# A change to a kernel

A Trainium2 kernel in Tile. Each change is traced through the code before it is run; then its result is given, and at the end why.

## The inputs

The reference program's inputs, by name, type and shape:

~~~text
L0_attn_hidden_states: float32 [1, 2048, 512]
L0_attn_in_proj_w: float32 [512, 2576]
L0_attn_conv_w: float32 [1536, 4]
L0_attn_conv_b: float32 [1536]
L0_attn_dt_bias: float32 [16]
L0_attn_A_log: float32 [16]
L0_attn_D: float32 [16]
L0_attn_norm_w: float32 [1024]
L0_attn_out_proj_w: float32 [1024, 512]
L0_attn_ln1_w: float32 [512]
L0_attn_ln2_w: float32 [512]
L0_attn_gate_w: float32 [512, 2048]
L0_attn_up_w: float32 [512, 2048]
L0_attn_down_w: float32 [2048, 512]
L0_ffn_Wr: float32 [512, 8]
L0_ffn_Wg: float32 [8, 512, 352]
L0_ffn_Wu: float32 [8, 512, 352]
L0_ffn_Wd: float32 [8, 352, 512]
~~~

## The kernel

This version passes the check below. Lines that stand in the diff are not repeated here, as marked.

~~~python
from contextlib import ExitStack
import concourse.bass as bass
import concourse.tile as tile
from concourse import mybir
from concourse._compat import with_exitstack
from concourse.masks import make_identity
F32 = mybir.dt.float32
I32 = mybir.dt.int32
AF = mybir.ActivationFunctionType
ALU = mybir.AluOpType
AX = mybir.AxisListType
PSUM = bass.MemoryType.PSUM
P = 128
T = 2048
D = 512
NK = D // P
NT = T // P
DI = 1024
NH = 16
HD = 64
TB = 256
NCH = TB // P
NB = T // TB
# ... lines 24 to 34 stand in the diff
@with_exitstack
def mamba_mlp_moe(ctx, tc, x, w_in, w_out, w_gate, w_up, w_down, par, wr, wg, wu, wd, out):
    nc = tc.nc
    def bc(ap, axis, n):
        ap = ap.unsqueeze(axis)
        shape = list(ap.shape)
# ... lines 41 to 54 stand in the diff
    w_c = pwin.tile([P, NK, DI], F32, name="w_c")
    w_z = pwin.tile([P, NK, DI], F32, name="w_z")
    w_dt = pwin.tile([P, NK, NH], F32, name="w_dt")
    w_o = pwo.tile([P, 8, D], F32, name="w_o")
    wr_sb = const.tile([P, NK, NE], F32, name="wr_sb")
    for t in range(NCH):
        load_x(t)
    nc.sync.dma_start(out=params, in_=par)
    w_in_k = w_in.rearrange("(k p) n -> p k n", p=P)
    nc.sync.dma_start(out=w_dt, in_=w_in_k[:, :, 2560:2576])
    nc.sync.dma_start(out=w_xb, in_=w_in_k[:, :, 0:512])
    for t in range(NCH, 2 * NCH):
        load_x(t)
    for g in range(2):
        nc.sync.dma_start(
            out=w_c[:, :, g * 512 : (g + 1) * 512], in_=w_in_k[:, :, 512 + g * 512 : 1024 + g * 512]
        )
    for g in range(2):
        nc.sync.dma_start(
# ... lines 74 to 81 stand in the diff
    ones = const.tile([P, P], F32, name="ones")
    nc.gpsimd.memset(ones, 1.0)
    tri = const.tile([P, P], F32, name="tri")
    nc.gpsimd.affine_select(
        out=tri, in_=ones, pattern=[[1, P]], compare_op=ALU.is_ge, fill=0.0, base=0, channel_multiplier=-1
    )
    late = const.tile([P, P], F32, name="late")
    nc.gpsimd.affine_select(
        out=late, in_=ones, pattern=[[-1, P]], compare_op=ALU.is_gt, fill=0.0, base=0, channel_multiplier=1
    )
    eps = const.tile([P, 1], F32, name="eps")
    nc.gpsimd.memset(eps, EPS)
    rank_i = const.tile([P, NE], I32, name="rank_i")
    nc.gpsimd.iota(rank_i, pattern=[[-1, NE]], base=NE, channel_multiplier=0)
    rank = const.tile([P, NE], F32, name="rank")
# ... lines 97 to 105 stand in the diff
    mv = const.tile([P, NT, 2], F32, name="mv")
    rstd = const.tile([P, NT], F32, name="rstd")
    rboth = const.tile([P, NT], F32, name="rboth")
# ... lines 109 to 120 stand in the diff
    ps_sg = psa_stack.enter_context(tc.tile_pool(name="ps_sg", bufs=2, space=PSUM))
    ps_y = psa_stack.enter_context(tc.tile_pool(name="ps_y", bufs=2, space=PSUM))
    ps_st = psa_stack.enter_context(tc.tile_pool(name="ps_st", bufs=1, space=PSUM))
# ... lines 124 to 130 stand in the diff
        nc.vector.tensor_tensor(ms, ms, rstd[:, lo:hi], ALU.mult)
        rsqrt_eps(rboth[:, lo:hi], ms)
        nc.vector.tensor_tensor(rboth[:, lo:hi], rboth[:, lo:hi], rstd[:, lo:hi], ALU.mult)
    def transposed(src, dst, weight=None):
        pt = ps_tr.tile([P, NK, P], F32, name="pt", tag="tr")
        for k in range(NK):
            nc.tensor.transpose(pt[:, k, :], src[:, k * P : (k + 1) * P], ident)
        if weight is None:
            nc.scalar.copy(dst, pt)
        else:
            nc.vector.tensor_tensor(dst, pt, bc(weight, 2, P), ALU.mult)
    def prepare(b):
        scales(b)
        hT = wa.tile([P, NK, TB], F32, name=f"hT{b}", tag="hT")
        for j in range(NCH):
            t = b * NCH + j
            hn = wa.tile([P, D], F32, name=f"hn{t}", tag="tok", bufs=3)
            nc.vector.tensor_scalar(
                hn, res[t], mv[:, t, 0:1], rboth[:, t : t + 1], ALU.subtract, ALU.mult
            )
            transposed(hn, hT[:, :, j * P : (j + 1) * P], params[:, C_L1 : C_L1 + NK])
        pdt = ps_tr.tile([P, NCH, NH], F32, name=f"pdt{b}", tag="tr")
        for j in range(NCH):
            for k in range(NK):
                nc.tensor.matmul(
                    pdt[:, j, :], hT[:, k, j * P : (j + 1) * P], w_dt[:, k, :],
                    start=(k == 0), stop=(k == NK - 1),
                )
        def small(name, bufs=2):
            return wa.tile([P, NCH, NH], F32, name=f"{name}{b}", tag=name, bufs=bufs)
        v, u, s, s2, acc = (small(n, 1) for n in ("v", "u", "s", "s2", "acc"))
        dt = small("dt")
        nc.vector.tensor_tensor(v, pdt, bc(params[:, C_DTB : C_DTB + NH], 1, NCH), ALU.add)
        nc.vector.scalar_tensor_tensor(u, v, -1.0, v, ALU.mult, ALU.min)
        nc.scalar.activation(u, u, AF.Exp)
        nc.vector.tensor_scalar_add(s, u, 2.0)
        nc.vector.reciprocal(s, s)
        nc.vector.tensor_tensor(s, s, u, ALU.mult)
        nc.vector.tensor_tensor(s2, s, s, ALU.mult)
        nc.vector.tensor_scalar_mul(acc, s2, 1.0 / 17.0)
        for c in (15.0, 13.0, 11.0, 9.0, 7.0, 5.0, 3.0):
            nc.vector.scalar_tensor_tensor(acc, acc, 1.0 / c, s2, ALU.add, ALU.mult)
        nc.vector.scalar_tensor_tensor(acc, acc, 1.0, s, ALU.add, ALU.mult)
        nc.vector.tensor_scalar_max(dt, v, 0.0)
        nc.vector.scalar_tensor_tensor(dt, acc, 2.0, dt, ALU.mult, ALU.add)
        dA = small("dA")
        nc.vector.tensor_tensor(dA, dt, bc(a_neg, 1, NCH), ALU.mult)
        n = NCH * NH
        pc = ps_tr.tile([P, P], F32, name=f"pc{b}", tag="tr")
        nc.tensor.matmul(pc[:n], dA.rearrange("p j h -> p (j h)"), tri, start=True, stop=True)
        rows = wa.tile([n, 2, P], F32, name=f"rows{b}", tag="rows", bufs=1)
        nc.vector.tensor_copy(rows[:, 0, :], pc[:n])
        nc.scalar.activation(rows[:, 1, :], pc[:n], AF.Exp)
        rows_d = scratch.tile([2, n, P], F32, name=f"rowsd{b}", tag="rowsd", bufs=NB)
        nc.sync.dma_start(out=rows_d.rearrange("a n q -> n a q"), in_=rows)
        pn = ps_tr.tile([P, NCH, NH], F32, name=f"pn{b}", tag="tr")
        nc.tensor.transpose(pn.rearrange("p j h -> p (j h)"), rows[:, 0, :], ident[:n, :n])
        ncum = small("ncum")
        nc.vector.tensor_scalar_mul(ncum, pn, -1.0)
        dtdec = small("dtdec")
        psum = ps_tr.tile([P, 2, NCH, NH], F32, name=f"psum{b}", tag="tr")
        nc.tensor.matmul(psum[:, 0], late, dA, start=True, stop=True)
        nc.tensor.matmul(psum[:, 1], ones, dA, start=True, stop=True)
        nc.scalar.activation(dtdec, psum[:, 0], AF.Exp)
        nc.vector.tensor_tensor(dtdec, dtdec, dt, ALU.mult)
        cd = wa.tile([P, NCH, 2, 4], F32, name=f"cd{b}", tag="cd")
        for half in range(2):
            part = slice(half * HD, (half + 1) * HD)
            tot = psum[part, 1].rearrange("p j (g h i) -> p j g h i", g=2, h=2)
            nc.scalar.activation(cd[part], tot[:, :, :, half, :], AF.Exp)
        return hT, dt, ncum, dtdec, cd, rows_d
    def spread(b, j, rows_d):
        t = b * NCH + j
        heads = rows_d[:, j * NH : (j + 1) * NH, :]
        cum = wa.tile([P, NH, P], F32, name=f"cum{t}", tag="cum")
        nc.sync.dma_start(out=cum, in_=bc(heads[0], 0, P))
        nc.gpsimd.affine_select(
            out=cum, in_=cum, pattern=[[0, NH], [1, P]], compare_op=ALU.is_ge, fill=-3.0e38,
            base=0, channel_multiplier=-1,
        )
        ec = None
        if t:
            ec = wa.tile([P, 2, 4, P], F32, name=f"ec{t}", tag="ec")
            for g in range(4):
                part = slice(g % 2 * HD, (g % 2 + 1) * HD)
                nc.sync.dma_start(out=ec[part, g // 2], in_=bc(heads[1, 4 * g : 4 * g + 4], 0, HD))
        return cum, ec
    def project(b, hT):
        xb = wa.tile([P, 4, TB], F32, name=f"xb{b}", tag="xb")
        cs = [wa.tile([P, 4, TB], F32, name=f"cs{b}_{g}", tag="cs", bufs=3) for g in range(2)]
        for pair in range(6):
            pm = ps_mm.tile([P, 2, TB], F32, name=f"pm{b}_{pair}", tag="mm")
            for m in range(2):
                ct = 2 * pair + m
                w, at = (w_xb, ct) if ct < 4 else (w_c, ct - 4)
                for k in range(NK):
                    nc.tensor.matmul(
                        pm[:, m, :], w[:, k, at * P : (at + 1) * P], hT[:, k, :],
                        start=(k == 0), stop=(k == NK - 1),
                    )
            pre = wa.tile([P, 2, TB + 3], F32, name=f"pre{b}_{pair}", tag="pre")
            hl = halo[:, 2 * pair : 2 * pair + 2, :]
            nc.scalar.copy(pre[:, :, 3:], pm)
            nc.gpsimd.tensor_copy(pre[:, :, 0:3], hl)
            nc.gpsimd.tensor_copy(hl, pre[:, :, TB : TB + 3])
            for m in range(2):
                ct = 2 * pair + m
                cw = params[:, C_CW + 4 * ct : C_CW + 4 * ct + 4]
                ca = wa.tile([P, TB], F32, name=f"ca{b}_{ct}", tag="ca")
                nc.vector.tensor_scalar_mul(ca, pre[:, m, 0:TB], cw[:, 0:1])
                for k in range(1, 4):
                    nc.vector.scalar_tensor_tensor(
                        ca, pre[:, m, k : k + TB], cw[:, k : k + 1], ca, ALU.mult, ALU.add
                    )
                dst = xb[:, ct, :] if ct < 4 else cs[(ct - 4) // 4][:, ct % 4, :]
                nc.scalar.activation(dst, ca, AF.Silu, bias=params[:, C_CB + ct : C_CB + ct + 1])
        zs = wa.tile([P, 8, TB], F32, name=f"zs{b}", tag="zs", bufs=1)
        for pair in range(4):
            pm = ps_mm.tile([P, 2, TB], F32, name=f"pz{b}_{pair}", tag="mm")
            for m in range(2):
                at = 2 * pair + m
                for k in range(NK):
                    nc.tensor.matmul(
                        pm[:, m, :], w_z[:, k, at * P : (at + 1) * P], hT[:, k, :],
                        start=(k == 0), stop=(k == NK - 1),
                    )
            nc.scalar.activation(zs[:, 2 * pair : 2 * pair + 2, :], pm, AF.Silu)
        return xb, cs, zs
    state = None
    def chunk(b, j, dt, ncum, dtdec, cd, cum, ec, xb, cs, zs):
        nonlocal state
        t = b * NCH + j
        tok = slice(j * P, (j + 1) * P)
        halves = [slice(half * HD, (half + 1) * HD) for half in range(2)]
        sdt = sdiag[t % 2]
        pt = ps_tr.tile([P, 4, P], F32, name=f"ptx{t}", tag="tr")
        for m in range(4):
            nc.tensor.transpose(pt[:, m, :], xb[:, m, tok], ident)
        xbt = wa.tile([P, 2, 4, HD], F32, name=f"xbt{t}", tag="xbt")
        nc.scalar.copy(xbt.rearrange("p a g d -> p (a g d)"), pt.rearrange("p a q -> p (a q)"))
        if t < NT - 1:
            xd = wa.tile([P, 4, 4, HD], F32, name=f"xd{t}", tag="xd", bufs=1)
            nc.vector.tensor_tensor(
                xd, bc(xbt[:, 0], 2, 4),
                bc(dtdec[:, j, :].rearrange("p (g i) -> p g i", g=4), 3, HD), ALU.mult,
            )
            pst = ps_st.tile([P, 2, 4, HD], F32, name=f"pst{t}", tag="st")
            for g in range(4):
                nc.tensor.matmul(pst[halves[g % 2], g // 2], xbt[:, 1, g, :], xd[:, g], start=True, stop=True)
        y = wa.tile([P, 8, P], F32, name=f"y{t}", tag="y")
        for gp in range(2):
            if t:
                nc.gpsimd.tensor_tensor(ec[:, gp], ec[:, gp], cs[gp][:, :, tok], ALU.mult)
            psc = [ps_sg.tile([P, 4, P], F32, name=f"psc{t}_{gp}_{half}", tag="sg") for half in range(2)]
            for half in range(2):
                rows = halves[half]
                nc.tensor.matmul(psc[half], xb[rows, 2 + gp, tok], cs[gp][rows, :, tok], start=True, stop=True)
            py = ps_y.tile([P, 4, P], F32, name=f"py{t}_{gp}", tag="y")
            if t:
                for i in range(4):
                    nc.tensor.matmul(
                        py[:, i, :], sdt[:, gp, i, :], ec[:, gp, i, :], start=(i == 0), stop=False,
                        skip_group_check=True,
                    )
            lts = []
            for half in range(2):
                g = 2 * gp + half
                lt = wa.tile([P, 4, P], F32, name=f"lt{t}_{g}", tag="lt", bufs=3)
                for i in range(4):
                    h = 4 * g + i
                    nc.scalar.activation(lt[:, i, :], cum[:, h, :], AF.Exp, bias=ncum[:, j, h : h + 1])
                for i in range(4):
                    h = 4 * g + i
                    nc.vector.scalar_tensor_tensor(
                        lt[:, i, :], lt[:, i, :], dt[:, j, h : h + 1], psc[half][:, i, :], ALU.mult, ALU.mult
                    )
                lts.append(lt)
            for half in range(2):
                nc.tensor.matmul(
                    py[halves[half]], xbt[:, 0, 2 * gp + half, :], lts[half], start=not t, stop=True,
                    skip_group_check=True,
                )
            for i in range(4):
                at = C_D + 4 * gp + i
                nc.vector.scalar_tensor_tensor(
                    y[:, 4 * gp + i, :], xb[:, gp, tok], params[:, at : at + 1], py[:, i, :], ALU.mult, ALU.add
                )
            yg = y[:, 4 * gp : 4 * gp + 4, :]
            nc.vector.tensor_tensor(yg, yg, zs[:, 4 * gp : 4 * gp + 4, tok], ALU.mult)
        if t < NT - 1:
            new = wa.tile([P, 2, 4, HD], F32, name=f"state{t}", tag="state")
            flat = new.rearrange("p g i d -> p (g i) d")
            if t:
                nc.gpsimd.tensor_tensor(
                    flat, state.rearrange("p g i d -> p (g i) d"),
                    bc(cd[:, j].rearrange("p g i -> p (g i)"), 2, HD), ALU.mult,
                )
                nc.vector.tensor_tensor(new, new, pst, ALU.add)
            else:
                nc.vector.tensor_copy(new, pst)
            state = new
            nxt = sdiag[(t + 1) % 2]
            for half in range(2):
                nc.scalar.copy(nxt[halves[half], :, :, half * HD : (half + 1) * HD], new[halves[half]])
        sq = wa.tile([P, 8, P], F32, name=f"sq{t}", tag="sq", bufs=1)
        nc.scalar.activation(sq[:, 0:4, :], y[:, 0:4, :], AF.Square)
        nc.scalar.activation(sq[:, 4:8, :], y[:, 4:8, :], AF.Square)
        for n in (4, 2, 1):
            nc.gpsimd.tensor_tensor(sq[:, 0:n, :], sq[:, 0:n, :], sq[:, n : 2 * n, :], ALU.add)
        pms = ps_tr.tile([P, 1], F32, name=f"pms{t}", tag="tr")
        nc.tensor.matmul(pms, sq[:, 0, :], ones[:, 0:1], start=True, stop=True)
        ry = wa.tile([P, 1], F32, name=f"ry{t}", tag="ry")
        rsqrt_eps(ry, pms, scale=1.0 / DI)
        po = ps_mm.tile([P, D], F32, name=f"po{t}", tag="mm")
        for m in range(8):
            nc.tensor.matmul(po, y[:, m, :], w_o[:, m, :], start=(m == 0), stop=(m == 7))
        h = wa.tile([P, D], F32, name=f"h{t}", tag="tok", bufs=3)
# ... lines 348 to 353 stand in the diff
        r2 = wa.tile([P, 1], F32, name=f"r2{t}", tag="r2")
        rsqrt_eps(r2, m2, scale=1.0 / D)
        nc.vector.tensor_scalar_mul(h2, h, r2)
        h2T = wa.tile([P, NK, P], F32, name=f"h2T{t}", tag="h2T", bufs=1)
        transposed(h2, h2T, params[:, C_L2 : C_L2 + NK])
        fb, off = divmod(t * P, FB)
# ... lines 360 to 457 stand in the diff
            nc.vector.tensor_tensor(tmp, src, bc(mx, 2, NE), ALU.is_equal)
# ... lines 459 to 508 stand in the diff
    from concourse.bass_utils import run_bass_kernel_spmd
    a = {k.split("_", 1)[1]: np.asarray(v) for k, v in inputs.items()}
    a = {k.removeprefix("attn_").removeprefix("ffn_"): v for k, v in a.items()}
    def paired(v, axis):
        v = np.moveaxis(v, axis, 0)
        rest = v.shape[1:]
        v = v.reshape(2, 2, 4, -1, *rest).swapaxes(1, 2).reshape(-1, *rest)
        return np.moveaxis(v, 0, axis)
    def columns(v):
        return v.reshape(-1, P).T
    w = a["in_proj_w"]
    w_in = np.concatenate(
        [w[:, DI : DI + 512], paired(w[:, DI + 512 : 2 * DI + 512], 1), paired(w[:, :DI], 1), w[:, 2 * DI + 512 :]],
        axis=1,
    )
    cw = np.concatenate([a["conv_w"][:512], paired(a["conv_w"][512:], 0)])
    cb = np.concatenate([a["conv_b"][:512], paired(a["conv_b"][512:], 0)])
    par = np.concatenate(
        [
            cw.reshape(12, P, 4).transpose(1, 0, 2).reshape(P, 48),
            columns(cb),
            columns(paired(a["norm_w"], 0)),
            columns(paired(np.repeat(a["D"], HD), 0)),
            columns(a["ln1_w"]),
            columns(a["ln2_w"]),
            np.broadcast_to(a["dt_bias"], (P, NH)),
            np.broadcast_to(a["A_log"], (P, NH)),
        ],
        axis=1,
    )
    ins = {
        "x": a["hidden_states"].reshape(T, D),
        "w_in": w_in,
        "w_out": paired(a["out_proj_w"], 0),
        "w_gate": a["gate_w"],
        "w_up": a["up_w"],
        "w_down": a["down_w"],
        "par": par,
        "wr": a["Wr"],
        "wg": a["Wg"],
        "wu": a["Wu"],
        "wd": a["Wd"],
    }
    nc = bacc.Bacc("TRN2", target_bir_lowering=False, num_devices=1)
    arrays, aps = {}, []
    for name, v in ins.items():
# ... lines 555 to 562 stand in the diff
~~~

## The check

Each version is built for the chip and then run in the instruction-level simulator with its race detector on. The run must end, and the outputs must be finite and agree with the reference within bounds. A version can fail by a data race, a semaphore race, a deadlock, NaN or inf, wrong values, a read of memory that it has not written, or a refusal by the build. The simulator fills memory that was never written with NaN and refuses most reads of bytes that still belong to an earlier tile. Tile gives a tile its slot at its first write; tiles of one tag take their slots in the order in which the code first writes them, while other ready work may be reordered; a deadlock over slots is found when the kernel is built.

## Change 1, to the kernel above

~~~diff
--- before.py
+++ after.py
@@ -24,11 +24,13 @@
 FB = 512
 NFB = T // FB
 DFF = 2048
-FC = 512
+FC = 128
 NFC = DFF // FC
 NE = 8
 EI = 352
 ET = [(0, 128), (128, 128), (256, 96)]
+NS = (2 * T + NE * (P - 1)) // P
+EW = NK * 2 * EI + len(ET) * D
 EPS = 1e-5
 C_CW, C_CB, C_NW, C_D, C_L1, C_L2, C_DTB, C_AL = 0, 48, 60, 68, 76, 80, 84, 100
 NPAR = 116
@@ -41,14 +43,15 @@
         shape[axis] = n
         return ap.to_broadcast(shape)
     const = ctx.enter_context(tc.tile_pool(name="const", bufs=1))
-    resp = ctx.enter_context(tc.tile_pool(name="resp", bufs=1))
     scratch = ctx.enter_context(tc.tile_pool(name="scratch", bufs=1, space=bass.MemoryType.DRAM))
-    res = [resp.tile([P, D], F32, name=f"res{t}", tag=f"res{t}") for t in range(NT)]
     pa_stack = ctx.enter_context(ExitStack())
+    xp = pa_stack.enter_context(tc.tile_pool(name="xp", bufs=8))
     pwo = pa_stack.enter_context(tc.tile_pool(name="pwo", bufs=1))
     win_stack = pa_stack.enter_context(ExitStack())
     pwin = win_stack.enter_context(tc.tile_pool(name="pwin", bufs=1, side="right"))
+    res = [None] * NT
     def load_x(t):
+        res[t] = xp.tile([P, D], F32, name=f"x{t}", tag="x")
         nc.sync.dma_start(out=res[t], in_=x[t * P : (t + 1) * P, :])
     params = const.tile([P, NPAR], F32, name="params")
     w_xb = pwin.tile([P, NK, 512], F32, name="w_xb")
@@ -74,8 +77,6 @@
             out=w_z[:, :, g * 512 : (g + 1) * 512], in_=w_in_k[:, :, 1536 + g * 512 : 2048 + g * 512]
         )
     nc.sync.dma_start(out=w_o, in_=w_out.rearrange("(t p) n -> p t n", p=P))
-    for t in range(2 * NCH, NT):
-        load_x(t)
     nc.sync.dma_start(out=wr_sb, in_=wr.rearrange("(k p) e -> p k e", p=P))
     ident = const.tile([P, P], F32, name="ident")
     make_identity(nc, ident)
@@ -97,9 +98,17 @@
     nc.vector.tensor_copy(rank, rank_i)
     halo = const.tile([P, 12, 3], F32, name="halo")
     nc.vector.memset(halo, 0.0)
-    sdiag = [const.tile([P, 2, 4, P], F32, name=f"sdiag{n}") for n in range(2)]
-    for sd in sdiag:
-        nc.gpsimd.memset(sd, 0.0)
+    count = const.tile([P, P], F32, name="count")
+    nc.gpsimd.iota(count, pattern=[[1, P]], base=0, channel_multiplier=0, allow_small_or_imprecise_dtypes=True)
+    count_hi = const.tile([P, P // NE], F32, name="count_hi")
+    nc.vector.tensor_scalar_mul(count_hi, count[:, 0 : P // NE], float(P))
+    place = const.tile([P, NT], F32, name="place")
+    nc.gpsimd.iota(place, pattern=[[P, NT]], base=1, channel_multiplier=1, allow_small_or_imprecise_dtypes=True)
+    upto = const.tile([P, NE, NE], F32, name="upto")
+    nc.gpsimd.affine_select(
+        out=upto, in_=ones[:, : NE * NE].rearrange("p (e f) -> p e f", e=NE), pattern=[[1, NE], [-1, NE]],
+        compare_op=ALU.is_ge, fill=0.0, base=0, channel_multiplier=0,
+    )
     a_neg = const.tile([P, NH], F32, name="a_neg")
     nc.scalar.activation(a_neg, params[:, C_AL : C_AL + NH], AF.Exp)
     nc.vector.tensor_scalar_mul(a_neg, a_neg, -1.0)
@@ -109,12 +118,17 @@
     def rsqrt_eps(dst, src, scale=1.0):
         nc.scalar.activation(dst, src, AF.Sqrt, bias=eps, scale=scale)
         nc.vector.reciprocal(dst, dst)
-    def stats(pool, t, dst):
-        st = pool.tile([P, 6], F32, name=f"bn{t}", tag="bn")
-        nc.vector.bn_stats(out=st, in_=res[t])
+    def stats(pool, src, dst):
+        st = pool.tile([P, 6], F32, name="bn", tag="bn")
+        nc.vector.bn_stats(out=st, in_=src)
         nc.vector.bn_aggr(out=dst, in_=st)
     h2d = [scratch.tile([P, NK, FB], F32, name=f"h2d{fb}", tag=f"h2d{fb}") for fb in range(NFB)]
+    resd = [scratch.tile([P, D], F32, name=f"resd{t}", tag=f"resd{t}") for t in range(NT)]
+    xnd = scratch.tile([T + P, D], F32, name="xnd", tag="xnd")
     wa = pa_stack.enter_context(tc.tile_pool(name="wa", bufs=2))
+    sdiag = [wa.tile([P, 2, 4, P], F32, name=f"sdiag{n}", tag=f"sdiag{n}", bufs=1) for n in range(2)]
+    for sd in sdiag:
+        nc.gpsimd.memset(sd, 0.0)
     psa_stack = pa_stack.enter_context(ExitStack())
     ps_mm = psa_stack.enter_context(tc.tile_pool(name="ps_mm", bufs=2, space=PSUM))
     ps_tr = psa_stack.enter_context(tc.tile_pool(name="ps_tr", bufs=1, space=PSUM))
@@ -124,7 +138,7 @@
     def scales(b):
         lo, hi = b * NCH, (b + 1) * NCH
         for t in range(lo, hi):
-            stats(wa, t, mv[:, t, :])
+            stats(wa, res[t], mv[:, t, :])
         rsqrt_eps(rstd[:, lo:hi], mv[:, lo:hi, 1])
         ms = wa.tile([P, NCH], F32, name=f"ms{lo}", tag="ms")
         nc.vector.tensor_tensor(ms, mv[:, lo:hi, 1], rstd[:, lo:hi], ALU.mult)
@@ -348,6 +362,7 @@
         nc.vector.tensor_scalar(h, res[t], mv[:, t, 0:1], rstd[:, t : t + 1], ALU.subtract, ALU.mult)
         nc.vector.scalar_tensor_tensor(h, po, ry, h, ALU.mult, ALU.add)
         nc.gpsimd.tensor_tensor(res[t], res[t], h, ALU.add)
+        nc.scalar.dma_start(out=resd[t], in_=res[t])
         h2 = wa.tile([P, D], F32, name=f"h2{t}", tag="tok", bufs=3)
         m2 = wa.tile([P, 1], F32, name=f"m2{t}", tag="m2")
         nc.scalar.activation(h2, h, AF.Square, accum_out=m2)
@@ -360,98 +375,89 @@
         nc.sync.dma_start(out=h2d[fb][:, :, off : off + P], in_=h2T)
     for m in range(8):
         nc.gpsimd.tensor_scalar_mul(w_o[:, m, :], w_o[:, m, :], params[:, C_NW + m : C_NW + m + 1])
-    wgu_stack = ctx.enter_context(ExitStack())
     def load_mlp(pool, c):
-        g = pool.tile([P, NK, FC], F32, name=f"mg{c}", tag="mg")
-        u = pool.tile([P, NK, FC], F32, name=f"mu{c}", tag="mu")
-        d = pool.tile([P, FC // P, D], F32, name=f"md{c}", tag="md", bufs=1)
+        g = pool.tile([P, NK, FC], F32, name="mg", tag="mg")
+        u = pool.tile([P, NK, FC], F32, name="mu", tag="mu")
+        d = pool.tile([P, D], F32, name="md", tag="md")
         cols = slice(c * FC, (c + 1) * FC)
         nc.sync.dma_start(out=g, in_=w_gate[:, cols].rearrange("(k p) n -> p k n", p=P))
         nc.sync.dma_start(out=u, in_=w_up[:, cols].rearrange("(k p) n -> p k n", p=P))
-        nc.sync.dma_start(out=d, in_=w_down[cols, :].rearrange("(k p) n -> p k n", p=P))
+        nc.sync.dma_start(out=d, in_=w_down[cols, :])
         return g, u, d
     ready = prepare(0)
     near = [spread(0, j, ready[-1]) for j in range(NCH)]
     for b in range(NB):
         hT, dt, ncum, dtdec, cd, _ = ready
         got = project(b, hT)
+        for t in range((b + 2) * NCH, min((b + 3) * NCH, NT)):
+            load_x(t)
         if b + 1 < NB:
             ready = prepare(b + 1)
         else:
             win_stack.close()
-            pmlp = wgu_stack.enter_context(tc.tile_pool(name="pmlp", bufs=2, side="right"))
+            pmlp = ctx.enter_context(tc.tile_pool(name="pmlp", bufs=2, side="right"))
             mlp_w = load_mlp(pmlp, 0)
         for j in range(NCH):
             chunk(b, j, dt, ncum, dtdec, cd, *near[j], *got)
             if b + 1 < NB:
                 near[j] = spread(b + 1, j, ready[-1])
     pa_stack.close()
-    xtp = ctx.enter_context(tc.tile_pool(name="xtp", bufs=NFB))
-    h2T = [xtp.tile([P, NK, FB], F32, name=f"h2T{fb}", tag="xT") for fb in range(NFB)]
-    for fb in range(NFB):
-        nc.scalar.dma_start(out=h2T[fb], in_=h2d[fb])
-    pw = ctx.enter_context(tc.tile_pool(name="pw", bufs=2))
-    wk = ctx.enter_context(tc.tile_pool(name="wk", bufs=2))
+    wk = ctx.enter_context(tc.tile_pool(name="wk", bufs=2, side="right"))
+    small_p = ctx.enter_context(tc.tile_pool(name="small_p", bufs=1, side="right"))
+    pexp = ctx.enter_context(tc.tile_pool(name="pexp", bufs=1))
     ps_g = ctx.enter_context(tc.tile_pool(name="ps_g", bufs=2, space=PSUM))
     ps_u = ctx.enter_context(tc.tile_pool(name="ps_u", bufs=2, space=PSUM))
     ps_d = ctx.enter_context(tc.tile_pool(name="ps_d", bufs=2, space=PSUM))
-    ps_tr = ctx.enter_context(tc.tile_pool(name="ps_tr2", bufs=1, space=PSUM))
-    ps_r = ctx.enter_context(tc.tile_pool(name="ps_r", bufs=1, space=PSUM))
+    ps_tr = ctx.enter_context(tc.tile_pool(name="ps_tr2", bufs=2, space=PSUM))
+    ew = pexp.tile([P, NE, EW], F32, name="ew")
+    NG = NK * 2 * EI
     def load_expert(e):
-        g = pw.tile([P, NK, EI], F32, name=f"eg{e}", tag="eg")
-        u = pw.tile([P, NK, EI], F32, name=f"eu{e}", tag="eu")
-        d = pw.tile([P, len(ET), D], F32, name=f"ed{e}", tag="ed")
-        nc.sync.dma_start(out=g, in_=wg[e].rearrange("(k p) n -> p k n", p=P))
-        nc.sync.dma_start(out=u, in_=wu[e].rearrange("(k p) n -> p k n", p=P))
+        gu = ew[:, e, :NG].rearrange("p (k a n) -> p k a n", k=NK, a=2)
+        d = ew[:, e, NG:].rearrange("p (m n) -> p m n", m=len(ET))
+        for a, w in enumerate((wg, wu)):
+            nc.sync.dma_start(out=gu[:, :, a, :], in_=w[e].rearrange("(k p) n -> p k n", p=P))
         nc.sync.dma_start(out=d[:, 0:2, :], in_=wd[e, 0 : 2 * P, :].rearrange("(k p) n -> p k n", p=P))
         nc.sync.dma_start(out=d[: EI - 2 * P, 2, :], in_=wd[e, 2 * P : EI, :])
-        return g, u, d
-    def hidden(xT, g, u, tiles, name):
-        a = wk.tile([P, 4, FB], F32, name=f"a{name}", tag="a")
-        for m, (lo, n) in enumerate(tiles):
-            pg = ps_g.tile([P, FB], F32, name=f"pg{name}_{m}", tag="g")
-            pu = ps_u.tile([P, FB], F32, name=f"pu{name}_{m}", tag="u")
-            for w, ps in ((g, pg), (u, pu)):
-                for k in range(NK):
-                    nc.tensor.matmul(
-                        ps[:n], w[:, k, lo : lo + n], xT[:, k, :], start=(k == 0), stop=(k == NK - 1)
-                    )
-            sg = wk.tile([P, FB], F32, name=f"sg{name}_{m}", tag="sg", bufs=3)
-            nc.scalar.activation(sg[:n], pg[:n], AF.Silu)
-            nc.vector.tensor_tensor(a[:n, m, :], sg[:n], pu[:n], ALU.mult)
-        return a
-    def down(a, d, tiles, j, name):
-        pd = ps_d.tile([P, D], F32, name=f"pd{name}_{j}", tag="d")
-        for m, (_, n) in enumerate(tiles):
-            nc.tensor.matmul(
-                pd, a[:n, m, j * P : (j + 1) * P], d[:n, m, :], start=(m == 0), stop=(m == len(tiles) - 1)
-            )
-        return pd
-    comb = const.tile([P, NT, NE], F32, name="comb")
+    def row(name):
+        return wk.tile([P, D], F32, name=name, tag="row", bufs=8)
+    def mid(shape, name):
+        return wk.tile([P, *shape], F32, name=name, tag="mid", bufs=7)
     NJ = FB // P
-    def route(fb):
-        xT = xtp.tile([P, NK, FB], F32, name=f"x2T{fb}", tag="xT")
-        mv2 = wk.tile([P, NJ, 2], F32, name=f"mv2{fb}", tag="mv2")
-        rs2 = wk.tile([P, NJ], F32, name=f"rs2{fb}", tag="rs2")
+    NHI = P // NE
+    zero = row("zero")
+    nc.gpsimd.memset(zero, 0.0)
+    nc.scalar.dma_start(out=xnd[T : T + P, :], in_=zero)
+    nc.scalar.dma_start(out=out[T : T + P, :], in_=zero)
+    lists = small_p.tile([P, 2, P], F32, name="lists")
+    nc.gpsimd.memset(lists, 0.0)
+    before = small_p.tile([P, NE], F32, name="before")
+    nc.gpsimd.memset(before, 0.0)
+    def small(name, *shape):
+        return small_p.tile([P, *shape], F32, name=name, tag=name)
+    def transposed(src, dst):
+        pt = ps_tr.tile([P, NK, P], F32, name="pt", tag="tr")
+        for k in range(NK):
+            nc.tensor.transpose(pt[:, k, :], src[:, k * P : (k + 1) * P], ident)
+        nc.scalar.copy(dst, pt)
+    def route(fb, rows):
+        mv2, rs2 = small("mv2", NJ, 2), small("rs2", NJ)
         for j in range(NJ):
-            stats(wk, fb * NJ + j, mv2[:, j, :])
+            stats(small_p, rows[j], mv2[:, j, :])
         rsqrt_eps(rs2, mv2[:, :, 1])
-        pl = ps_r.tile([P, NJ, NE], F32, name=f"pl{fb}", tag="r")
+        pl = ps_tr.tile([P, NJ, NE], F32, name=f"pl{fb}", tag="tr")
         for j in range(NJ):
-            xn = wk.tile([P, D], F32, name=f"xn{fb}_{j}", tag="xn")
-            nc.vector.tensor_scalar(
-                xn, res[fb * NJ + j], mv2[:, j, 0:1], rs2[:, j : j + 1], ALU.subtract, ALU.mult
-            )
-            cols = slice(j * P, (j + 1) * P)
-            transposed(xn, xT[:, :, cols])
+            t = fb * NJ + j
+            nc.scalar.dma_start(out=out[t * P : (t + 1) * P, :], in_=rows[j])
+            xn = row(f"xn{t}")
+            nc.vector.tensor_scalar(xn, rows[j], mv2[:, j, 0:1], rs2[:, j : j + 1], ALU.subtract, ALU.mult)
+            nc.scalar.dma_start(out=xnd[t * P : (t + 1) * P, :], in_=xn)
+            xT = mid([NK, P], f"xT{t}")
+            transposed(xn, xT)
             for k in range(NK):
-                nc.tensor.matmul(
-                    pl[:, j, :], xT[:, k, cols], wr_sb[:, k, :], start=(k == 0), stop=(k == NK - 1)
-                )
-        def small(name, *shape):
-            return wk.tile([P, NJ, *shape], F32, name=f"{name}{fb}", tag=name)
-        lg, l2, ex, tmp, o1, o2 = (small(n, NE) for n in ("lg", "l2", "ex", "tmp", "o1", "o2"))
-        m1, m2, mr, den = (small(n) for n in ("rm1", "rm2", "mr", "den"))
+                nc.tensor.matmul(pl[:, j, :], xT[:, k, :], wr_sb[:, k, :], start=(k == 0), stop=(k == NK - 1))
+        lg, l2, tmp = (small(n, NJ, NE) for n in ("lg", "l2", "tmp"))
+        chosen = [small(n, NJ, NE) for n in ("o1", "o2")]
+        m1, m2, mr = (small(n, NJ) for n in ("rm1", "rm2", "mr"))
         nc.vector.tensor_copy(lg, pl)
         def top(src, mx, oh):
             nc.vector.tensor_reduce(mx, src, AX.X, ALU.max)
@@ -459,50 +465,187 @@
             nc.vector.tensor_tensor(tmp, tmp, bc(rank, 1, NJ), ALU.mult)
             nc.vector.tensor_reduce(mr, tmp, AX.X, ALU.max)
             nc.vector.tensor_tensor(oh, tmp, bc(mr, 2, NE), ALU.is_equal)
-        top(lg, m1, o1)
-        nc.vector.scalar_tensor_tensor(l2, o1, -3.0e38, lg, ALU.mult, ALU.add)
-        top(l2, m2, o2)
-        nc.vector.tensor_tensor(o1, o1, o2, ALU.add)
-        nc.vector.tensor_tensor(ex, lg, bc(m1, 2, NE), ALU.subtract)
-        nc.scalar.activation(ex, ex, AF.Exp)
-        nc.vector.tensor_tensor(ex, ex, o1, ALU.mult)
-        nc.vector.tensor_reduce(den, ex, AX.X, ALU.add)
-        nc.vector.reciprocal(den, den)
-        nc.vector.tensor_tensor(comb[:, fb * NJ : (fb + 1) * NJ, :], ex, bc(den, 2, NE), ALU.mult)
+        top(lg, m1, chosen[0])
+        nc.vector.scalar_tensor_tensor(l2, chosen[0], -3.0e38, lg, ALU.mult, ALU.add)
+        top(l2, m2, chosen[1])
+        wt = [small(n, NJ) for n in ("wt1", "wt2")]
+        nc.vector.tensor_tensor(m2, m2, m1, ALU.subtract)
+        nc.scalar.activation(m2, m2, AF.Exp)
+        nc.vector.tensor_scalar_add(wt[0], m2, 1.0)
+        nc.vector.reciprocal(wt[0], wt[0])
+        nc.vector.tensor_tensor(wt[1], m2, wt[0], ALU.mult)
+        both, prior = small("both", NJ, NE), small("prior", NJ, NE)
+        nc.vector.tensor_tensor(both, *chosen, ALU.add)
+        nc.vector.tensor_copy(prior[:, 0, :], before)
+        for j in range(1, NJ):
+            nc.vector.tensor_tensor(prior[:, j, :], prior[:, j - 1, :], both[:, j - 1, :], ALU.add)
+        nc.vector.tensor_tensor(before, prior[:, NJ - 1, :], both[:, NJ - 1, :], ALU.add)
+        pr = ps_tr.tile([P, NJ, NE], F32, name=f"pr{fb}", tag="tr")
+        nc.tensor.matmul(pr, tri, both, start=True, stop=False)
+        nc.tensor.matmul(pr, ones, prior, start=False, stop=True)
+        pls = ps_tr.tile([P, 2, P], F32, name=f"pls{fb}", tag="tr")
+        for n in range(2):
+            at, hi, lo = small("at", NJ), small("hi", NJ), small("lo", NJ)
+            nc.vector.tensor_tensor(tmp, chosen[n], pr, ALU.mult)
+            nc.vector.tensor_reduce(at, tmp, AX.X, ALU.add)
+            nc.vector.tensor_scalar_add(at, at, -1.0)
+            oh = small("oh", NJ, NHI)
+            nc.vector.tensor_tensor(oh, bc(at, 2, NHI), bc(count_hi, 1, NJ), ALU.is_ge)
+            nc.vector.tensor_reduce(hi, oh, AX.X, ALU.add)
+            nc.vector.tensor_scalar_add(hi, hi, -1.0)
+            nc.vector.scalar_tensor_tensor(lo, hi, -float(P), at, ALU.mult, ALU.add)
+            nc.vector.tensor_tensor(oh, bc(hi, 2, NHI), bc(count[:, :NHI], 1, NJ), ALU.is_equal)
+            ohl = mid([NJ, P], f"ohl{fb}_{n}")
+            nc.vector.tensor_tensor(ohl, bc(lo, 2, P), bc(count, 1, NJ), ALU.is_equal)
+            for pair in range(NJ // 2):
+                js = slice(2 * pair, 2 * pair + 2)
+                v = mid([2, 2, P], f"v{fb}_{n}_{pair}")
+                col = v[:, :, 0, :].rearrange("p j (e h) -> p j e h", e=NE)
+                nc.vector.tensor_tensor(col, bc(chosen[n][:, js], 3, NHI), bc(oh[:, js], 2, NE), ALU.mult)
+                nc.vector.tensor_tensor(v[:, :, 1, :], v[:, :, 0, :], bc(wt[n][:, js], 2, P), ALU.mult)
+                at_t = place[:, fb * NJ + 2 * pair : fb * NJ + 2 * pair + 2]
+                nc.vector.tensor_tensor(v[:, :, 0, :], v[:, :, 0, :], bc(at_t, 2, P), ALU.mult)
+                for j in range(2):
+                    nc.tensor.matmul(
+                        pls, ohl[:, 2 * pair + j, :], v[:, j],
+                        start=(n == 0 and pair == 0 and j == 0), stop=(n == 1 and pair == NJ // 2 - 1 and j == 1),
+                    )
+        nc.vector.tensor_tensor(lists, lists, pls, ALU.add)
+    def mlp(fb, hT, rows, c, w):
+        g, u, d = w
+        pg = ps_g.tile([P, FB], F32, name=f"pg{fb}_{c}", tag="g")
+        pu = ps_u.tile([P, FB], F32, name=f"pu{fb}_{c}", tag="u")
+        for wt, ps in ((g, pg), (u, pu)):
+            for k in range(NK):
+                nc.tensor.matmul(ps, wt[:, k, :], hT[:, k, :], start=(k == 0), stop=(k == NK - 1))
+        a = mid([FB], f"a{fb}_{c}")
+        nc.scalar.activation(a, pg, AF.Silu)
+        nc.vector.tensor_tensor(a, a, pu, ALU.mult)
+        return a
+    def mlp_down(fb, rows, c, held):
+        for j in range(NJ):
+            pd = ps_d.tile([P, D], F32, name=f"pd{fb}_{c}_{j}", tag="d")
+            for m, (a, d) in enumerate(held):
+                nc.tensor.matmul(
+                    pd, a[:, j * P : (j + 1) * P], d, start=(m == 0), stop=(m == len(held) - 1)
+                )
+            nc.vector.tensor_tensor(rows[j], rows[j], pd, ALU.add)
+    def load_block(fb):
+        hT = wk.tile([P, NK, FB], F32, name=f"h2T{fb}", tag="h2T")
+        nc.scalar.dma_start(out=hT, in_=h2d[fb])
+        rows = [row(f"r{fb}_{j}") for j in range(NJ)]
+        for j in range(NJ):
+            nc.scalar.dma_start(out=rows[j], in_=resd[fb * NJ + j])
+        return hT, rows
+    block = load_block(0)
+    for fb in range(NFB):
+        hT, rows = block
+        held = []
+        for c in range(NFC):
+            w = mlp_w
+            if fb < NFB - 1 or c < NFC - 1:
+                mlp_w = load_mlp(pmlp, (c + 1) % NFC)
+            if c % 8 == 4:
+                load_expert(2 * fb + c // 8)
+            if c == NFC - 2 and fb < NFB - 1:
+                block = load_block(fb + 1)
+            held.append((mlp(fb, hT, rows, c, w), w[2]))
+            if len(held) == 2:
+                mlp_down(fb, rows, c, held)
+                held = []
+        route(fb, rows)
+    pn = ps_tr.tile([P, NE], F32, name="pn", tag="tr")
+    nc.tensor.matmul(pn, ones, before, start=True, stop=True)
+    tiles, upto_e, gt, up8 = small("tiles", NE), small("upto_e", NE), small("gt", NE, NHI), small("up8", NE, NE)
+    nc.vector.tensor_tensor(gt, bc(pn, 2, NHI), bc(count_hi, 1, NE), ALU.is_gt)
+    nc.vector.tensor_reduce(tiles, gt, AX.X, ALU.add)
+    nc.vector.tensor_scalar_max(tiles, tiles, 1.0)
+    nc.vector.tensor_tensor(up8, upto, bc(tiles, 1, NE), ALU.mult)
+    nc.vector.tensor_reduce(upto_e, up8, AX.X, ALU.add)
+    past, exp_f, col = mid([NS, NE], "past"), small("exp_f", NS), small("col", NS)
+    nc.vector.tensor_tensor(past, bc(upto_e, 1, NS), bc(count[:, :NS], 2, NE), ALU.is_le)
+    nc.vector.tensor_reduce(exp_f, past, AX.X, ALU.add)
+    nc.vector.tensor_tensor(past, past, bc(tiles, 1, NS), ALU.mult)
+    nc.vector.tensor_reduce(col, past, AX.X, ALU.add)
+    nc.vector.tensor_tensor(col, count[:, :NS], col, ALU.subtract)
+    nc.vector.scalar_tensor_tensor(col, exp_f, float(NHI), col, ALU.mult, ALU.add)
+    exp_i = small_p.tile([P, NS], I32, name="exp_i")
+    nc.vector.tensor_scalar_min(exp_f, exp_f, NE - 1.0)
+    nc.vector.tensor_copy(exp_i, exp_f)
+    sel = small("sel", NS)
+    nc.vector.tensor_scalar(col, col, place[:, 0:1], 1.0, ALU.subtract, ALU.add)
+    nc.vector.tensor_scalar(sel, col, 0.0, None, ALU.is_equal)
+    plt = ps_tr.tile([P, 2, P], F32, name="plt", tag="tr")
+    for n in range(2):
+        nc.tensor.transpose(plt[:, n, :], lists[:, n, :], ident)
+    lists_t = mid([2, P], "lists_t")
+    nc.vector.tensor_copy(lists_t, plt)
+    pi = ps_tr.tile([P, 2, NS], F32, name="pi", tag="tr")
+    for n in range(2):
+        nc.tensor.matmul(pi[:, n, :], lists_t[:, n, :], sel, start=True, stop=True)
+    idx_f, tok_w, idx = small("idx_f", NS), small("tok_w", NS), small_p.tile([P, NS], I32, name="idx")
+    spare = small("spare", 1)
+    nc.vector.tensor_scalar_add(spare, place[:, 0:1], float(T))
+    nc.vector.tensor_copy(tok_w, pi[:, 1, :])
+    nc.vector.tensor_scalar(idx_f, pi[:, 0, :], 0.0, spare, ALU.is_equal, ALU.mult)
+    nc.vector.scalar_tensor_tensor(idx_f, idx_f, -1.0, pi[:, 0, :], ALU.add, ALU.add)
+    nc.vector.tensor_copy(idx, idx_f)
+    def gather(s):
+        xg = row(f"xg{s}")
+        nc.gpsimd.indirect_dma_start(
+            out=xg, out_offset=None, in_=xnd, in_offset=bass.IndirectOffsetOnAxis(ap=idx[:, s : s + 1], axis=0)
+        )
+        return xg
+    def front(s, xg):
+        xT = mid([NK, P], f"xgT{s}")
+        transposed(xg, xT)
         return xT
-    x2T = [None] * NFB
-    mt = [(m * P, P) for m in range(FC // P)]
-    exp_w = None
-    for c in range(NFC):
-        g, u, d = mlp_w
-        if c + 1 < NFC:
-            mlp_w = load_mlp(pmlp, c + 1)
-        else:
-            exp_w = load_expert(0)
-        for fb in range(NFB):
-            name = f"m{c}_{fb}"
-            a = hidden(h2T[fb], g, u, mt, name)
-            for j in range(NJ):
-                pd = down(a, d, mt, j, name)
-                r = res[fb * NJ + j]
-                nc.vector.tensor_tensor(r, r, pd, ALU.add)
-            if c == NFC - 1:
-                x2T[fb] = route(fb)
-    for e in range(NE):
-        g, u, d = exp_w
-        if e + 1 < NE:
-            exp_w = load_expert(e + 1)
-        for fb in range(NFB):
-            name = f"e{e}_{fb}"
-            a = hidden(x2T[fb], g, u, ET, name)
-            for j in range(NJ):
-                t = fb * NJ + j
-                pd = down(a, d, ET, j, name)
-                nc.vector.scalar_tensor_tensor(
-                    res[t], pd, comb[:, t, e : e + 1], res[t], ALU.mult, ALU.add
-                )
-                if e == NE - 1:
-                    nc.scalar.dma_start(out=out[t * P : (t + 1) * P, :], in_=res[t])
+    def hidden(s, xT):
+        e = nc.tensor.value_load(exp_i[0:1, s : s + 1], min_val=0, max_val=min(s, NE - 1))
+        w = ew[:, bass.DynSlice(e, 1), :].rearrange("p a n -> p (a n)")
+        pg = ps_g.tile([P, EI], F32, name=f"epg{s}", tag="g")
+        pu = ps_u.tile([P, EI], F32, name=f"epu{s}", tag="u")
+        for k in range(NK):
+            for a, ps in enumerate((pg, pu)):
+                lo = (2 * k + a) * EI
+                nc.tensor.matmul(ps, xT[:, k, :], w[:, lo : lo + EI], start=(k == 0), stop=(k == NK - 1))
+        h = mid([EI], f"eh{s}")
+        nc.scalar.activation(h, pg, AF.Silu)
+        nc.vector.tensor_tensor(h, h, pu, ALU.mult)
+        return h, w
+    def back(s, h, w):
+        pt = ps_tr.tile([P, len(ET), P], F32, name=f"pht{s}", tag="tr")
+        for m, (lo, n) in enumerate(ET):
+            nc.tensor.transpose(pt[:n, m, :], h[:, lo : lo + n], ident)
+        hT = mid([len(ET), P], f"ehT{s}")
+        nc.vector.tensor_copy(hT[:, 0:2, :], pt[:, 0:2, :])
+        nc.scalar.copy(hT[: EI - 2 * P, 2, :], pt[: EI - 2 * P, 2, :])
+        pd = ps_d.tile([P, D], F32, name=f"epd{s}", tag="d")
+        for m, (lo, n) in enumerate(ET):
+            nc.tensor.matmul(
+                pd, hT[:n, m, :], w[:n, NG + m * D : NG + (m + 1) * D], start=(m == 0), stop=(m == len(ET) - 1)
+            )
+        y = row(f"ey{s}")
+        nc.vector.tensor_scalar_mul(y, pd, tok_w[:, s : s + 1])
+        nc.gpsimd.indirect_dma_start(
+            out=out, out_offset=bass.IndirectOffsetOnAxis(ap=idx[:, s : s + 1], axis=0), in_=y, in_offset=None,
+            compute_op=ALU.add,
+        )
+    AHEAD = 3
+    got = [gather(s) for s in range(AHEAD)]
+    xT = front(0, got.pop(0))
+    last = None
+    for s in range(NS):
+        if s + AHEAD < NS:
+            got.append(gather(s + AHEAD))
+        cur = xT
+        if s + 1 < NS:
+            xT = front(s + 1, got.pop(0))
+        h = hidden(s, cur)
+        if last:
+            back(s - 1, *last)
+        last = h
+    back(NS - 1, *last)
 def kernel(**inputs):
     import numpy as np
     import concourse.bacc as bacc
@@ -555,8 +698,8 @@
         v = np.ascontiguousarray(v)
         arrays[f"in_{name}"] = v
         aps.append(nc.dram_tensor(f"in_{name}", v.shape, F32, kind="ExternalInput").ap())
-    out = nc.dram_tensor("out_0", (T, D), F32, kind="ExternalOutput").ap()
+    out = nc.dram_tensor("out_0", (T + P, D), F32, kind="ExternalOutput").ap()
     with tile.TileContext(nc) as tc:
         mamba_mlp_moe(tc, *aps, out)
     r = run_bass_kernel_spmd(nc, [arrays], core_ids=[0])
-    return r.results[0]["out_0"].reshape(1, T, D)
+    return r.results[0]["out_0"][:T].reshape(1, T, D)
~~~

### Trace

1. Hunks in order.
- Constants: `FC = 128`, so `NFC = 16`; `NS = (4096 + 1016) // 128 = 39`; `EW = 2816 + 1536 = 4352`.
- `resp` goes; `xp` (tag `x`, 8 slots) holds `res[t]`, filled by `load_x`; the late bulk load goes.
- `sdiag` moves to `wa`; `count`, `count_hi`, `place`, `upto` join `const`.
- `stats` takes a source; DRAM tiles `resd[t]` and `xnd` [2176, 512] appear.
- `chunk` stores `res[t]` to `resd[t]` on the scalar queue.
- `load_mlp`: tags `mg`, `mu`, `md`, 2 slots each. `load_x` moves into the block loop.
- Second phase pools: `wk` (tags `row` 8, `mid` 7, `h2T` 2), `small_p`, `pexp`; PSUM pools `ps_g`, `ps_u`, `ps_d`, `ps_tr2`, 2 each.
- `route` builds per-expert token lists; `mlp`, `mlp_down`, `load_block` run per block of 512 tokens.
- Tail: slot tables, `gather`, `front`, `hidden`, `back` with an accumulating scatter into `out`.
- `out` grows to T + P rows; the host slices it.

2. `xp` slots. Before the loop x0..x3 are loaded. Trip b=0 loads 4 and 5, b=2 loads 8 and 9, b=5 loads 14 and 15, b=6 and 7 load none. x8 needs x0, whose last readers are `chunk(0, 0)`'s add and its `resd` store, both traced in trip 0. `prepare(b + 1)` reads tiles loaded a trip earlier or in the preamble. No cycle, and each tile is written before `stats` reads it.

3. Space of the second phase, in bytes with each tile rounded up to 32: `pexp` 8 * 4352 * 4 = 139264. `wk` = 8 * 2048 + 7 * 2048 + 2 * 8192 = 47104. `pmlp` = 3 tags * 2 * 2048 = 12288. The printed `const` tiles come to about 4128. `small_p`: `lists` 1024, `gt` 512, `oh` and `up8` 512, seven NS-wide tiles 1120, the rest about 1376, together 4544. The sum is 207328. The Trainium skill's SBUF page gives about 208 KiB usable, so the printed total fits with about 5,500 bytes left. PSUM is 2+2+2+2 = 8 banks, exactly full. The first phase loses 16 KiB through `xp`, and `sdiag` only moves.

4. `md` slots: at odd c, `held` keeps d(c-1) and d(c) is live, while `load_mlp` has traced d(c+1). Does the third `md` block anything needed? d(c+1) waits for `mlp_down` of c, which needs g, u, d of c, all earlier on the sync queue. The expert loads behind it are not needed by that `mlp_down`. Closed, since that `mlp_down` needs neither d(c+1) nor them.

5. `row` slots. The factory is `wk.tile([P, D], F32, name=name, tag="row", bufs=8)`. First writes in code order:
- `zero`, by memset; its readers are two DMAs into `xnd` and `out`, after which its slot is free.
- `block = load_block(0)`: r0_0..r0_3 by DMA. Four live.
- fb=0, c=0..13: `mlp_down` adds in place into `rows[j]`; no new `row`.
- c=14: `if c == NFC - 2 and fb < NFB - 1: block = load_block(fb + 1)`, true as NFC - 2 = 14 and 0 < 3. Four DMAs write r1_0..r1_3. With `zero` released, 8 - 4 = 4 slots are free and all four are taken. Eight live.
- c=15: in-place adds into r0_j only.
- `route(0, rows)`, j=0: `xn = row(f"xn{t}")` then `nc.vector.tensor_scalar(xn, rows[j], ...)`. This is the ninth live tile of the tag.

6. Can any of the eight be released before xn0 is written? r0_0 is read by `stats`, by the DMA to `out`, and by this very `tensor_scalar` that writes xn0; its release comes after that instruction. r0_1, r0_2 and r0_3 are read by the `tensor_scalar` of j=1, 2, 3, which write xn1, xn2, xn3. Those are first written after xn0, so they cannot take a slot before it. r1_0..r1_3 are read by `mlp_down(1, ...)` and last by the `tensor_scalar` of `route(1, rows)`, which writes xn4 to xn7, later again in the tag order. Every release therefore sits behind xn0's own slot.

7. Could reordering give xn0 a slot before r1_3? Tiles of one tag are first written in code order, and `load_block(1)` at c=14 comes before `route(0, rows)` after the loop. So the r1 writes take the slots first. Could the old block be dropped by rebinding `block`? `hT, rows = block` holds the old list, and the release follows the accessors in any case, of which the read in `route` is one. The cycle is: xn0 waits for a slot, r0_0's slot waits for xn0's write. It rests on the code order of the first writes and on the reads of the held rows, so every schedule has it.

8. `mid` slots for comparison: two held `a` tiles, then in `route` one xT at a time, later `ohl` with `v`; in the tail xT(s), xT(s+1), h(s), h(s-1), hT(s-1), five at most. Seven suffice. `ps_tr2`: `pl` holds one slot while `pt` tiles pass through the other; then `pr` and `pls` take two, `pl` being freed by the copy into `lg`. No cycle there.

9. Route arithmetic. `tri` as stationary gives an inclusive prefix over partitions, `ones` times `prior` adds earlier tokens, and -1 gives a 0-based position. `hi` counts multiples of 128 not above it, less one, and `lo` is the rest. Column e*16+hi matches `v`'s (e h) view. `pls` is one group of eight matmuls, started once. Weights 1/(1+e) and e/(1+e) are the normalised top-two softmax. These close.

10. Tail. Empty list places give 0, so `idx` = (p+1+T) - 1 = T+p, at most 2175, inside 2176 rows; those `xnd` rows are written from `zero`. Real places give `place` - 1. `pi` is [P, 2, 39], one bank. The DMA page of the Trainium skill says duplicates inside one scatter lose additions and that accumulates on the same bytes need a wait between DMAs. Inside one scatter an expert's tokens are distinct and spare rows differ by p. Between scatters the order must come from dependency tracking on `out`, which is a plain DRAM tensor and not a pool tile; the printed lines do not settle whether it is tracked. That is a possible race only, and it would be met only in a kernel that builds.

11. Ranking. The slot cycle of tag `row` is certain and found as the slots are given, before anything is simulated. The order of accesses to `out` is open and later. No operand, space or bank refusal was found before it. The forecast is a deadlock over the eight `row` slots, at xn0 in `route(0, rows)`, after the block-1 rows have been prefetched.

Verdict before the run: it deadlocks (chance of passing: 4 in 100).

### Result

The version deadlocked.

~~~text
DeadlockException: Deadlock detected!
Tile h2T3_6341 (needed by I-6342, InstDMACopy from kernel.py::535) is waiting for a slot of tag 'h2T' of pool 'wk' (bufs=2); all of that tag's slots are held by h2T1_5103, h2T2_5722.
Tile md_5351 (needed by I-5354, InstDMACopy from kernel.py::385) is waiting for a slot of tag 'md' (without tag= or offset=, a tile's tag is its name) of pool 'pmlp' (bufs=2); all of that tag's slots are held by md_5128, md_5332.
Tile xn0_5179 (needed by I-5180, InstTensorScalarPtr from kernel.py::452) is waiting for a slot of tag 'row' of pool 'wk' (bufs=8); all of that tag's slots are held by r0_0_4703, r0_1_4704, r0_2_4705, r0_3_4706, r1_0_5105, r1_1_5106, r1_2_5107, r1_3_5108.
Tile mg_5403 (needed by I-5406, InstDMACopy from kernel.py::383) is waiting for a slot of tag 'mg' (without tag= or offset=, a tile's tag is its name) of pool 'pmlp' (bufs=2); all of that tag's slots are held by mg_5349, mg_5384.
Tile pg1_2_5390 (needed by I-5392, InstMatmult from kernel.py::520) is waiting for a slot of tag 'g' of pool 'ps_g' (bufs=2); all of that tag's slots are held by pg1_0_5336, pg1_1_5355.
Tile pu1_2_5391 (needed by I-5396, InstMatmult from kernel.py::520) is waiting for a slot of tag 'u' of pool 'ps_u' (bufs=2); all of that tag's slots are held by pu1_0_5337, pu1_1_5356.
Tile mu_5404 (needed by I-5407, InstDMACopy from kernel.py::384) is waiting for a slot of tag 'mu' (without tag= or offset=, a tile's tag is its name) of pool 'pmlp' (bufs=2); all of that tag's slots are held by mu_5350, mu_5385.
If the tiles on a line above must be live at the same time, raise bufs= for their tag or give some of them another tag.
  line 702, in kernel: with tile.TileContext(nc) as tc:
~~~

## Trying a fix

Steps 5 to 7 found it: the message's xn0_5179 is step 5's ninth `row` tile, and r0_0 to r0_3 with r1_0 to r1_3 are its eight holders. The repair gives `xn` a slot outside `row`; `mid` has equal width and room.

~~~diff
--- before.py
+++ after.py
@@ -449,5 +449,5 @@
             t = fb * NJ + j
             nc.scalar.dma_start(out=out[t * P : (t + 1) * P, :], in_=rows[j])
-            xn = row(f"xn{t}")
+            xn = mid([D], f"xn{t}")
             nc.vector.tensor_scalar(xn, rows[j], mv2[:, j, 0:1], rs2[:, j : j + 1], ALU.subtract, ALU.mult)
             nc.scalar.dma_start(out=xnd[t * P : (t + 1) * P, :], in_=xn)
~~~

`row` now holds at most two blocks of four, and `route(0, rows)` can finish without a ninth. In `mid`, each `xn` waits only for short-lived earlier tiles, so seven slots suffice; a tile stays 2048 bytes, so the space total does not move. The waits on `h2T`, `md`, `mg`, `mu`, `g` and `u` follow from the stalled route. The open risk is ordering between scatters into `out`, or another tail fault that the deadlock hid. Chance of passing: 77 in 100.

The patched version passed the check.

The run confirms that moving `xn` to `mid` ends the deadlock, and the check found no second failure behind it; it was not run on a chip. The patch cures the fault and keeps the `load_block` prefetch. It gives `xn` no slots of its own: `xn` now shares the seven of `mid` with the other tiles of that tag, in `route` with `xT`, `ohl` and `v`. A ninth `row` slot, 2048 bytes of the about 5,500 left, is another place to mend; it was not run.

## Why change 1 failed

The deciding rule is Tile's: first writes of a tag keep code order, and a slot returns only after the last accessor of its tile. Before the change `xn` had its own tag `xn` in `wk` with `bufs=2`, and the rows stood in `resp` under one tag each, so neither could wait for a slot that the other held.

On a chip. The build stops while the instructions are being ordered, so no program exists and nothing reaches a chip.

The trace in hindsight. Steps 5 to 7 decided it, and they hold. Step 4's closing of `md` also stands: in the patched version its two slots are unchanged and the check passes.

Step 10 left the order of the accumulating scatters into `out` open. The patched version keeps those lines and passes, so the simulator's race detector found no fault there; what happens on a chip is not settled by that.

To carry over. When a change prefetches the next block's tiles into a tag shared with temporaries, count current block, next block and the first temporary against `bufs`, and, when they are more than `bufs`, check whether some held tile can be released before the temporary is first written. If each held tile still has an access in the instruction that writes the temporary, or in one that must come after it, no slot comes free.
